# Transformer decoder layer with self-attention, cross-attention and an FP8 gated feed-forward

A Trainium2 kernel in raw Bass, and a series of changes to it. Each change is traced through the code, then its result is given.

The kernel walks one static schedule of steps; each compute engine runs the same step loop in its own block and takes its part of the jobs in `JOBS`. Attention is cut into 64 units: TensorE forms scores, VectorE takes maxima, ScalarE exponentiates into `probs`, GpSimd multiplies by the reciprocal sums, and TensorE turns the result and multiplies it by V, `LAG` steps after the scores. Projections, layer-norm transposes and the down projection rotate through three PSUM banks, while weights pass through a three-slot staging ring and are split into high and low parts or cast to FP8. Small SBUF rings carry data between engines. Counting semaphores, mostly with one increment per finished tile or unit, order readers and overwrites, together with each engine's program order.

## The inputs

The reference program's inputs, by name, type and shape:

~~~text
x: float32 [8, 112, 512]
ctx_512: float32 [8, 375, 128]
L0_attn_Wq: float32 [512, 512]
L0_attn_bq: float32 [512]
L0_attn_Wk: float32 [512, 512]
L0_attn_bk: float32 [512]
L0_attn_Wv: float32 [512, 512]
L0_attn_bv: float32 [512]
L0_attn_Wo: float32 [512, 512]
L0_attn_bo: float32 [512]
L0_xattn_Wq: float32 [512, 512]
L0_xattn_Wkv_expand: float32 [1024, 128]
L0_xattn_Wout: float32 [512, 512]
L0_ffn_w_gating: float32 [2, 512, 2048]
L0_ffn_w_linear: float32 [2048, 512]
~~~

## The kernel

This version passes the check below.

~~~python
from contextlib import ExitStack
import numpy as np
import concourse.bass as bass
from concourse import mybir
F32 = mybir.dt.float32
F32R = mybir.dt.float32r
BF16 = mybir.dt.bfloat16
F8 = mybir.dt.float8e4
ALU = mybir.AluOpType
ACT = mybir.ActivationFunctionType
AX_X = mybir.AxisListType.X
P = 128
B, S, E = 8, 112, 512
H, D = 16, 32
L = 128
F = 2048
N = B * S
NT = N // P
HALF = N // 2
CROSS_GROUPS = [slice(0, 3 * P), slice(3 * P, 5 * P), slice(5 * P, N)]
FFN_GROUPS = [slice(0, 3 * P), slice(3 * P, N)]
KT = E // P
FT = F // P
RG = P // D
UNITS = B * RG
EPS = 1e-5
MASKED = -1.0e38
STAGE = 1024
SLOTS = 3
LAG = 3
LEAD = 13
JOBS = {0: ["turn 0"], 1: ["turn 1"], 2: ["turn 2"], 3: ["turn 3"], 4: ["qk 0", "turn 4"], 5: ["qk 1"],
        6: ["qk 2", "turn 5"], 7: ["qk 3"], 8: ["qk 4", "turn 6"], 9: ["qk 5"], 10: ["qk 6"], 11: ["qk 7"], 12: ["v 0"]}
JOBS |= {LEAD + u: jobs for u, jobs in {
    0: ["v 1"], 2: ["qk 8"], 3: ["v 2"], 4: ["qk 9"], 5: ["v 3"], 6: ["qk 10"], 7: ["qk 11"],
    8: ["qk 12"], 9: ["qk 13"], 10: ["qk 14"], 11: ["v 4"], 12: ["qk 15"], 13: ["v 5"], 14: ["v 6"], 15: ["v 7"],
    16: ["wo 0"], 17: ["wo 1"], 18: ["v 8"], 19: ["turn 7", "v 9"], 20: ["wo 2"], 21: ["turn 8", "xp 0", "xp 1"],
    22: ["xp 2", "xp 3", "v 10"], 23: ["turn 9"], 24: ["wo 3"], 25: ["xp 4"], 26: ["xp 5"], 27: ["xp 6", "turn 10"],
    28: ["wo 4"], 29: ["xp 7"], 30: ["v 11"], 31: ["turn 11"],
    32: ["wo 5"], 33: ["xp 8", "xp 9"], 34: ["xp 10", "xp 11", "v 12"], 35: ["turn 12"], 36: ["wo 6"], 37: ["xp 12"],
    38: ["xp 13"], 39: ["turn 13"], 40: ["xp 14"], 41: ["xp 15"], 42: ["v 13", "xp 16"], 43: ["xp 17", "xp 18"],
    44: ["xp 19", "v 14"], 45: ["xp 20"], 46: ["xp 21"], 47: ["xp 22"], 48: ["wo 7"], 49: ["xp 23"], 50: ["v 15"],
    51: ["turn 14"], 52: ["wo 8"], 54: ["wo 9"], 55: ["turn 15"], 57: ["wo 10", "turn 16"],
    60: ["wo 11", "turn 17"],
    63: ["turn 18"], 64: ["wo 12"], 65: ["ffn 0"], 66: ["ffn 1"], 67: ["turn 19", "ffn 2"], 68: ["wo 13", "ffn 3"],
    69: ["ffn 4"], 70: ["ffn 5"], 71: ["turn 20", "ffn 6"]}.items()}
JOBS |= {LEAD + 72 + i: [f"ffn {7 + i}"] for i in range(25)}
JOBS |= {LEAD + 97 + t: [f"down {t}"] for t in range(NT)}
STEPS = max(JOBS) + 4
def jobs_at(step):
    return [(kind, int(i)) for kind, i in (job.split() for job in JOBS.get(step, []))]
IN_ORDER = [job for step in range(STEPS) for job in jobs_at(step)]
RINGED = [job for job in IN_ORDER if job[0] != "ffn"]
PIECES = [("wqk", 0), ("wqk", 1), ("wqk", 2), ("wqk", 3), ("wv", 0), ("wv", 1), ("wo", 0), ("wo", 1), ("wxkv", 0),
          ("ctx", 0), ("wxq", 0), ("wxq", 1)] + [("ffn", i) for i in range(18)] + [("wxo", 0), ("wxo", 1)]\
    + [("ffn", i) for i in range(18, 24)]
PIECE_AT = [2, 3, 4, 4, 6, 8] + [LEAD + u for u in [1, 4, 7, 14, 17, 18, *range(19, 37), 38, 39, *range(40, 46)]]
assert len(PIECE_AT) == len(PIECES)
SPLIT = [n for n, p in enumerate(PIECES) if p[0] != "ffn"]
DVE_PIECES = [n for n, p in enumerate(PIECES) if p[0] == "ffn" or n in (0, 2, 3)]
POOL_PIECES = [n for n in range(len(PIECES)) if n not in DVE_PIECES]
BO_AT = [LEAD + u for u in (2, 3, 5, 6, 8, 9, 11)]
LN1_GROUPS = [(0, 2), (2, 2), (4, 3)]
def piece_number(name, i):
    return PIECES.index((name, i))
def decoder_layer(nc, x, ctxT, wqk, bqk, wv, bv, wo, bo, wxq, wxkv, wxo, wg, wl, ident_in, ident_in16, rope_in, mask_in, out):
    with ExitStack() as stack:
        def sb(name, shape, dt):
            return stack.enter_context(nc.sbuf_tensor(name, shape, dt))
        def sem(name):
            return stack.enter_context(nc.semaphore(name))
        def over(name, shape, dt, at):
            return nc.alloc_sbuf_tensor_at(name, shape, dt, offset=at)
        xres = sb("xres", [P, NT, E], F32)
        xT_hi = sb("xT_hi", [P, KT, N], F32R)
        xT_lo = sb("xT_lo", [P, KT, N], F32R)
        qT = sb("qT", [P, KT, N], F32)
        kT = sb("kT", [P, KT, N], F32)
        v_sb = sb("v_sb", [S, B, E], F32)
        w1_at = nc.sbuf_base
        w1_hi = sb("w1_hi", [P, KT, 2 * E], F32R)
        w1_lo = sb("w1_lo", [P, KT, 2 * E], F32R)
        wg8 = over("wg8", [P, KT, 2 * F], F8, w1_at)
        wl8 = over("wl8", [P, FT, E], F8, w1_at + KT * 2 * F)
        x8T = over("x8T", [P, KT, N], F8, w1_at + KT * 2 * F + FT * E)
        w2_at = nc.sbuf_base
        w2_hi = sb("w2_hi", [P, KT, E], F32R)
        w2_lo = sb("w2_lo", [P, KT, E], F32R)
        act8 = over("act8", [P, FT, N], F8, w2_at)
        w3_hi = sb("w3_hi", [P, KT, E], F32R)
        w3_lo = sb("w3_lo", [P, KT, E], F32R)
        wxkv_hi = sb("wxkv_hi", [P, 2 * E], F32R)
        wxkv_lo = sb("wxkv_lo", [P, 2 * E], F32R)
        ctx_hi = over("ctx_hi", [P, N], F32R, w1_at + KT * 2 * F + FT * E + KT * N)
        ctx_lo = sb("ctx_lo", [P, N], F32R)
        stage = sb("stage", [P, SLOTS, STAGE], F32)
        xhat = sb("xhat", [P, 2, E], F32)
        probs = sb("probs", [P, 3, HALF], F32)
        probsT = sb("probsT", [P, 2, HALF], F32)
        rope_at = nc.sbuf_base
        biased = sb("biased", [P, 2, HALF], F32)
        swapped = sb("swapped", [P, 2, HALF], F32)
        cosined = sb("cosined", [P, 2, HALF], F32)
        gate16 = over("gate16", [P, 2, E], BF16, rope_at)
        gelu16 = over("gelu16", [P, 2, E], BF16, rope_at + 4 * E)
        up16 = over("up16", [P, 2, E], BF16, rope_at + 8 * E)
        prod16 = over("prod16", [P, 2, E], BF16, rope_at + 12 * E)
        stats = sb("stats", [P, 3 * NT, 6], F32)
        moments = sb("moments", [P, 3 * NT, 2], F32)
        rstd = sb("rstd", [P, 3 * NT], F32)
        minus_half = sb("minus_half", [P, 1], F32)
        negmax = sb("negmax", [P, 3, RG], F32)
        sums = sb("sums", [P, 3, RG], F32)
        rsums = sb("rsums", [P, 3, RG], F32)
        ident = sb("ident", [P, P], F32)
        ident16 = sb("ident16", [P, P], BF16)
        mask = sb("mask", [P, S], BF16)
        rope = sb("rope", [P, 4, S], F32)
        bqk_sb = sb("bqk_sb", [P, 2 * KT], F32)
        bv_sb = sb("bv_sb", [P, E], F32)
        bo_sb = sb("bo_sb", [P, E], F32)
        bank = [stack.enter_context(nc.psum_tensor(f"bank{i}", [P, 512], F32)) for i in range(8)]
        SCORES = bank[0:2]
        PROBS_T = bank[2]
        ATT_OUT = bank[3:5]
        LIN = bank[5:8]
        GATE, UP = bank[0:2], [bank[3], bank[2]]
        x_in = [sem(f"x_in{n}") for n in range(3)]
        ident_read = sem("ident_read")
        const_in = sem("const_in")
        bias_in = sem("bias_in")
        stage_in = [sem(f"stage_in{i}") for i in range(SLOTS)]
        hi_ready = sem("hi_ready")
        dve_piece = sem("dve_piece")
        pool_piece = sem("pool_piece")
        half_ready = sem("half_ready")
        stats_ready = sem("stats_ready")
        moments_ready = sem("moments_ready")
        var_eps_ready = sem("var_eps_ready")
        rstd_ready = sem("rstd_ready")
        xhat_ready = sem("xhat_ready")
        turned = sem("turned")
        xT_hi_ready = sem("xT_hi_ready")
        xT_lo_ready = sem("xT_lo_ready")
        x8T_ready = sem("x8T_ready")
        qk_done = sem("qk_done")
        qk_biased = sem("qk_biased")
        qk_swapped = sem("qk_swapped")
        qk_sin = sem("qk_sin")
        qk_cos = sem("qk_cos")
        qk_ready = sem("qk_ready")
        v_done = sem("v_done")
        v_ready = sem("v_ready")
        bo_added = sem("bo_added")
        scores_done = sem("scores_done")
        negmax_ready = sem("negmax_ready")
        exp_ready = sem("exp_ready")
        rsum_ready = sem("rsum_ready")
        probs_ready = sem("probs_ready")
        probs_turned = sem("probs_turned")
        probsT_ready = sem("probsT_ready")
        pv_done = sem("pv_done")
        oT_hi_ready = sem("oT_hi_ready")
        oT_lo_ready = sem("oT_lo_ready")
        rows_done = sem("rows_done")
        resid_ready = sem("resid_ready")
        xqk_done = sem("xqk_done")
        xqk_ready = sem("xqk_ready")
        gate_done = sem("gate_done")
        up_done = sem("up_done")
        gate16_ready = sem("gate16_ready")
        gelu_ready = sem("gelu_ready")
        up16_ready = sem("up16_ready")
        prod_ready = sem("prod_ready")
        act8_ready = sem("act8_ready")
        down_done = sem("down_done")
        down16_ready = sem("down16_ready")
        out_ready = sem("out_ready")
        stored = [sem(f"stored{i}") for i in range(2)]
        down16 = probsT[:].rearrange("p a n -> p (a n)").bitcast(BF16)[:, 0:2 * E].rearrange(
            "p (a n) -> p a n", a=2)
        block = stack.enter_context(nc.Block())
        def wait_piece(eng, name, i):
            n = piece_number(name, i)
            if n in DVE_PIECES:
                eng.wait_ge(dve_piece, DVE_PIECES.index(n) + 1)
            else:
                eng.wait_ge(pool_piece, POOL_PIECES.index(n) + 1)
        def wait_staged(eng, n):
            eng.wait_ge(stage_in[n % SLOTS], 16 * (n // SLOTS + 1))
        def piece_ap(n, part):
            name, i = PIECES[n]
            if name == "wqk":
                return (w1_hi, w1_lo)[part][:, i, :]
            if name in ("wv", "wxq"):
                return (w2_hi, w2_lo)[part][:, 2 * i:2 * i + 2, :]
            if name in ("wo", "wxo"):
                return (w3_hi, w3_lo)[part][:, 2 * i:2 * i + 2, :]
            if name == "wxkv":
                return (wxkv_hi, wxkv_lo)[part][:, :]
            return (ctx_hi, ctx_lo)[part][:, :]
        def staged(n, like=None):
            name = PIECES[n][0]
            width = N if name == "ctx" else STAGE
            raw = stage[:, n % SLOTS, 0:width]
            return raw.rearrange("p (k n) -> p k n", k=2) if name in ("wv", "wxq", "wo", "wxo") else raw
        def source(n):
            name, i = PIECES[n]
            if name == "wqk":
                return wqk[i * P:(i + 1) * P, :]
            if name in ("wv", "wo", "wxq", "wxo"):
                w = {"wv": wv, "wo": wo, "wxq": wxq, "wxo": wxo}[name]
                return w.rearrange("(k p) n -> p k n", p=P)[:, 2 * i:2 * i + 2, :]
            if name == "wxkv":
                return wxkv[:, :]
            if name == "ctx":
                return ctxT[:, :, 0:S]
            if i < 16:
                return wg[i // 4 * P:(i // 4 + 1) * P, i % 4 * STAGE:(i % 4 + 1) * STAGE]
            return wl.rearrange("(c p) n -> p c n", p=P)[:, 2 * (i - 16):2 * (i - 16) + 2, :]
        def staged_dst(n):
            name, i = PIECES[n]
            raw = stage[:, n % SLOTS, :]
            if name == "ctx":
                return raw[:, 0:N].rearrange("p (b s) -> p b s", b=B)
            if name in ("wv", "wxq", "wo", "wxo") or (name == "ffn" and i >= 16):
                return raw.rearrange("p (k n) -> p k n", k=2)
            return raw
        def lin_bank(kind, i):
            return LIN[RINGED.index((kind, i)) % len(LIN)]
        def wait_lin_free(pe, kind, i):
            place = RINGED.index((kind, i)) - len(LIN)
            if place < 0:
                return
            kind, i = RINGED[place]
            if kind == "qk":
                pe.wait_ge(qk_biased, i + 1)
            elif kind == "v":
                pe.wait_ge(v_ready, i + 1)
            elif kind == "turn":
                if i < 2 * NT:
                    pe.wait_ge(xT_lo_ready, i + 1)
                else:
                    pe.wait_ge(x8T_ready, i - 2 * NT + 1)
            elif kind == "wo":
                pe.wait_ge(resid_ready, i + 1)
            elif kind == "xp":
                pe.wait_ge(xqk_ready, i + 1)
            else:
                pe.wait_ge(down16_ready, i + 1)
        def unit_at(step):
            return step - LEAD if 0 <= step - LEAD < 2 * UNITS else None
        @block.sync
        def _(sp):
            def load_x(n):
                first, count = LN1_GROUPS[n]
                sp.dma_start(xres[:, first:first + count, :],
                             x.rearrange("(t p) e -> p t e", p=P)[:, first:first + count, :]).then_inc(x_in[n], 16)
            def load_piece(n):
                if n >= SLOTS:
                    wait_piece(sp, *PIECES[n - SLOTS])
                sp.dma_start(staged_dst(n), source(n)).then_inc(stage_in[n % SLOTS], 16)
            load_x(0)
            load_x(1)
            sp.dma_start(ident[:], ident_in).then_inc(ident_read, 16)
            for n in range(SLOTS):
                load_piece(n)
            load_x(2)
            sp.dma_start(rope[:], rope_in).then_inc(const_in, 16)
            sp.dma_start(bqk_sb[:], bqk).then_inc(const_in, 16)
            load_piece(SLOTS)
            sp.dma_start(ident16[:], ident_in16).then_inc(const_in, 16)
            sp.dma_start(mask[0:S, :], mask_in).then_inc(const_in, 16)
            load_piece(SLOTS + 1)
            sp.dma_start(bv_sb[:], bv.rearrange("(a n) -> a n", a=1).to_broadcast([P, E])).then_inc(bias_in, 16)
            sp.dma_start(bo_sb[:], bo.rearrange("(a n) -> a n", a=1).to_broadcast([P, E])).then_inc(bias_in, 16)
            for n in range(SLOTS + 2, len(PIECES)):
                load_piece(n)
            for t in range(NT):
                sp.wait_ge(out_ready, t + 1)
                sp.dma_start(out[t * P:(t + 1) * P, :], xhat[:, t % 2, :]).then_inc(stored[t % 2], 16)
            sp.wait_ge(stored[0], 16 * (-(-NT // 2)))
            sp.wait_ge(stored[1], 16 * (NT // 2))
        def hi_of(act, n):
            wait_staged(act, n)
            name = PIECES[n][0]
            if name == "ctx":
                act.wait_ge(qk_done, 2 * 2 * KT)
            if name == "wxq":
                act.wait_ge(v_done, B)
            if name == "wxo":
                act.wait_ge(rows_done, NT)
            nc.scalar.activation(piece_ap(n, 0), staged(n), ACT.Copy).then_inc(hi_ready, 1)
        def lo_of(eng, n):
            eng.wait_ge(hi_ready, SPLIT.index(n) + 1)
            engine, signal = (nc.vector, dve_piece) if n in DVE_PIECES else (nc.gpsimd, pool_piece)
            engine.tensor_tensor(piece_ap(n, 1), staged(n), piece_ap(n, 0).bitcast(F32),
                                 ALU.subtract).then_inc(signal, 1)
        @block.gpsimd
        def _(pool):
            def rstd_of(first, count, at):
                cols = slice(first, first + count)
                pool.wait_ge(moments_ready, first + count)
                nc.gpsimd.tensor_scalar(rstd[:, cols], moments[:, cols, 1], EPS, None, ALU.add)\
                    .then_inc(var_eps_ready, 1)
                pool.wait_ge(var_eps_ready, at + 1)
                nc.gpsimd.tensor_tensor(rstd[:, cols], rstd[:, cols], minus_half[:].to_broadcast([P, count]),
                                        ALU.pow).then_inc(rstd_ready, 1)
            def cosine(i):
                pool.wait_ge(qk_biased, i + 1)
                if i >= 2:
                    pool.wait_ge(qk_ready, i - 1)
                cos = rope[:, 0 if i % (2 * KT) < KT else 2, :]
                nc.gpsimd.tensor_tensor(
                    cosined[:, i % 2, :].rearrange("p (b s) -> p b s", b=B // 2),
                    biased[:, i % 2, :].rearrange("p (b s) -> p b s", b=B // 2),
                    cos.unsqueeze(1).to_broadcast([P, B // 2, S]), ALU.mult).then_inc(qk_cos, 1)
            nc.gpsimd.memset(minus_half[:], -0.5).then_inc(half_ready, 1)
            pool.wait_ge(half_ready, 1)
            for at, (first, count) in enumerate(LN1_GROUPS):
                rstd_of(first, count, at)
            for step in range(STEPS):
                if step == 5:
                    pool.wait_ge(const_in, 16 * 4)
                if step == LEAD:
                    pool.wait_ge(bias_in, 16 * 2)
                for kind, i in jobs_at(step - 1):
                    if kind == "qk":
                        cosine(i)
                    if kind == "wo":
                        rstd_of(NT + i, 1, len(LN1_GROUPS) + i)
                g = unit_at(step - 1)
                if g is not None:
                    pool.wait_ge(rsum_ready, g + 1)
                    pr = probs[0:S, g % 3, :].rearrange("p (t k) -> p t k", t=RG)
                    nc.gpsimd.tensor_tensor(pr, pr, rsums[0:S, g % 3, :].unsqueeze(2).to_broadcast([S, RG, S]),
                                            ALU.mult).then_inc(probs_ready, 1)
                if step in BO_AT:
                    t = BO_AT.index(step)
                    pool.wait_ge(xhat_ready, t + 1)
                    nc.gpsimd.tensor_tensor(xres[:, t, :], xres[:, t, :], bo_sb[:], ALU.add).then_inc(bo_added, 1)
                for n in POOL_PIECES:
                    if PIECE_AT[n] == step:
                        lo_of(pool, n)
        @block.scalar
        def _(act):
            def turned_hi(t):
                act.wait_ge(turned, t + 1)
                src = lin_bank("turn", t)[:, :].rearrange("p (k n) -> p k n", k=KT)
                cols = slice(t % NT * P, (t % NT + 1) * P)
                nc.scalar.activation(xT_hi[:, :, cols], src, ACT.Copy).then_inc(xT_hi_ready, 1)
            def add_bias(i):
                act.wait_ge(qk_done, i + 1)
                if i >= 2:
                    act.wait_ge(qk_swapped, i - 1)
                    act.wait_ge(qk_cos, i - 1)
                m = i % (2 * KT)
                nc.scalar.activation(biased[:, i % 2, :], lin_bank("qk", i)[:, 0:HALF], ACT.Identity,
                                     bias=bqk_sb[:, m:m + 1]).then_inc(qk_biased, 1)
            def cross_qk(i):
                act.wait_ge(xqk_done, i + 1)
                group, is_q, m = CROSS_GROUPS[i // (2 * KT)], i // KT % 2, i % KT
                nc.scalar.activation((qT if is_q else kT)[:, m, group],
                                     lin_bank("xp", i)[:, 0:group.stop - group.start], ACT.Copy,
                                     scale=float(D) ** -0.5 if is_q else 1.0).then_inc(xqk_ready, 1)
            def exps(g):
                act.wait_ge(negmax_ready, g + 1)
                if g >= 3:
                    act.wait_ge(probs_turned, g - 2)
                for t in range(RG):
                    cols = slice(t * S, (t + 1) * S)
                    last = nc.scalar.activation(probs[0:S, g % 3, cols], SCORES[g % 2][0:S, cols], ACT.Exp,
                                                bias=negmax[0:S, g % 3, t:t + 1],
                                                accum_out=sums[0:S, g % 3, t:t + 1])
                last.then_inc(exp_ready, 1)
            def output_hi(g):
                act.wait_ge(pv_done, g + 1)
                b = g // RG % B
                nc.scalar.activation(xT_hi[:, :, b * S:(b + 1) * S],
                                     ATT_OUT[b % 2][:, 0:HALF].rearrange("p (r q) -> p r q", r=RG),
                                     ACT.Copy).then_inc(oT_hi_ready, 1)
            def gelu(i):
                width = FFN_GROUPS[i // FT].stop - FFN_GROUPS[i // FT].start
                act.wait_ge(gate_done, i + 1)
                if i >= 2:
                    act.wait_ge(gelu_ready, i - 1)
                nc.scalar.activation(gate16[:, i % 2, 0:width], GATE[i % 2][:, 0:width], ACT.Copy)\
                    .then_inc(gate16_ready, 1)
                act.wait_ge(gate16_ready, i + 1)
                if i >= 2:
                    act.wait_ge(prod_ready, i - 1)
                nc.scalar.activation(gelu16[:, i % 2, 0:width], gate16[:, i % 2, 0:width], ACT.Gelu_apprx_tanh)\
                    .then_inc(gelu_ready, 1)
            def down_round(t):
                act.wait_ge(down_done, t + 1)
                if t >= 2:
                    act.wait_ge(out_ready, t - 1)
                nc.scalar.activation(down16[:, t % 2, :], lin_bank("down", t)[:, :], ACT.Copy)\
                    .then_inc(down16_ready, 1)
            for step in range(STEPS):
                if step == 5:
                    act.wait_ge(const_in, 16 * 4)
                g = unit_at(step - LAG - 1)
                if g is not None and g % RG == RG - 1:
                    output_hi(g)
                for kind, i in jobs_at(step - 1):
                    if kind == "turn" and i < 2 * NT:
                        turned_hi(i)
                    if kind == "qk":
                        add_bias(i)
                    if kind == "xp":
                        cross_qk(i)
                    if kind == "ffn":
                        gelu(i)
                    if kind == "down":
                        down_round(i)
                g = unit_at(step)
                if g is not None:
                    exps(g)
                for n in SPLIT:
                    if PIECE_AT[n] == step:
                        hi_of(act, n)
        @block.vector
        def _(dve):
            swap_halves = [(i + D // 2) % D for i in range(D)]
            def stats_of(t):
                nc.vector.bn_stats(stats[:, t, :], xres[:, t % NT, :]).then_inc(stats_ready, 1)
                dve.wait_ge(stats_ready, t + 1)
                nc.vector.bn_aggr(moments[:, t, :], stats[:, t, :]).then_inc(moments_ready, 1)
            def normalise(t):
                if t < NT:
                    dve.wait_ge(rstd_ready, next(n for n, (a, c) in enumerate(LN1_GROUPS) if t < a + c) + 1)
                else:
                    dve.wait_ge(rstd_ready, len(LN1_GROUPS) + t - NT + 1)
                if t >= 2:
                    dve.wait_ge(turned, t - 1)
                nc.vector.tensor_scalar(xhat[:, t % 2, :], xres[:, t % NT, :], moments[:, t, 0:1], rstd[:, t:t + 1],
                                        ALU.subtract, ALU.mult).then_inc(xhat_ready, 1)
            def turned_lo(t):
                dve.wait_ge(xT_hi_ready, t + 1)
                cols = slice(t % NT * P, (t % NT + 1) * P)
                nc.vector.tensor_tensor(xT_lo[:, :, cols],
                                        lin_bank("turn", t)[:, :].rearrange("p (k n) -> p k n", k=KT),
                                        xT_hi[:, :, cols].bitcast(F32), ALU.subtract).then_inc(xT_lo_ready, 1)
            def turned8(t):
                dve.wait_ge(turned, t + 1)
                cols = slice(t % NT * P, (t % NT + 1) * P)
                nc.vector.tensor_copy(x8T[:, :, cols], lin_bank("turn", t)[:, :].rearrange("p (k n) -> p k n", k=KT),
                                      saturate=True).then_inc(x8T_ready, 1)
            def rotate(i):
                m, h = i % (2 * KT), i // (2 * KT)
                turned_q = swapped[:, i % 2, :]
                by_batch = turned_q.rearrange("p (b s) -> p b s", b=B // 2)
                dve.wait_ge(qk_biased, i + 1)
                if i >= 2:
                    dve.wait_ge(qk_ready, i - 1)
                nc.vector.stream_shuffle(turned_q, biased[:, i % 2, :], swap_halves).then_inc(qk_swapped, 1)
                dve.wait_ge(qk_swapped, i + 1)
                sin = rope[:, 1 if m < KT else 3, :]
                nc.vector.tensor_tensor(by_batch, by_batch, sin.unsqueeze(1).to_broadcast([P, B // 2, S]),
                                        ALU.mult).then_inc(qk_sin, 1)
                dve.wait_ge(qk_sin, i + 1)
                dve.wait_ge(qk_cos, i + 1)
                nc.vector.tensor_tensor((qT if m < KT else kT)[:, m % KT, h * HALF:(h + 1) * HALF],
                                        cosined[:, i % 2, :], turned_q, ALU.add).then_inc(qk_ready, 1)
            def v_out(i):
                dve.wait_ge(v_done, i + 1)
                src, dst = lin_bank("v", i)[0:S, :], v_sb[:, i % B, :]
                if i < B:
                    nc.vector.tensor_tensor(dst, src, bv_sb[0:S, :], ALU.add).then_inc(v_ready, 1)
                else:
                    nc.vector.tensor_copy(dst, src).then_inc(v_ready, 1)
            def residual(t):
                dve.wait_ge(rows_done, t + 1)
                if t < NT:
                    dve.wait_ge(bo_added, t + 1)
                nc.vector.tensor_tensor(xres[:, t % NT, :], lin_bank("wo", t)[:, :], xres[:, t % NT, :], ALU.add)\
                    .then_inc(resid_ready, 1)
                dve.wait_ge(resid_ready, t + 1)
                stats_of(NT + t)
            def cast8(n):
                i = PIECES[n][1]
                wait_staged(dve, n)
                if i == 0:
                    dve.wait_ge(qk_done, 2 * 2 * KT)
                if i < 16:
                    dst = wg8[:, i // 4, i % 4 * STAGE:(i % 4 + 1) * STAGE]
                    src = stage[:, n % SLOTS, :]
                else:
                    dst = wl8[:, 2 * (i - 16):2 * (i - 16) + 2, :]
                    src = stage[:, n % SLOTS, :].rearrange("p (k n) -> p k n", k=2)
                nc.vector.tensor_copy(dst, src, saturate=True).then_inc(dve_piece, 1)
            def output_lo(g):
                b = g // RG % B
                cols = slice(b * S, (b + 1) * S)
                dve.wait_ge(oT_hi_ready, g // RG + 1)
                nc.vector.tensor_tensor(xT_lo[:, :, cols], ATT_OUT[b % 2][:, 0:HALF].rearrange("p (r q) -> p r q", r=RG),
                                        xT_hi[:, :, cols].bitcast(F32), ALU.subtract).then_inc(oT_lo_ready, 1)
            def probsT_out(g):
                dve.wait_ge(probs_turned, g + 1)
                if g >= 2:
                    dve.wait_ge(pv_done, g - 1)
                nc.vector.tensor_copy(probsT[0:S, g % 2, :], PROBS_T[0:S, 0:HALF]).then_inc(probsT_ready, 1)
            def maxima(g):
                dve.wait_ge(scores_done, g + 1)
                nc.vector.tensor_reduce(negmax[0:S, g % 3, :],
                                        SCORES[g % 2][0:S, 0:HALF].rearrange("p (t k) -> p t k", t=RG),
                                        AX_X, ALU.max, negate=True).then_inc(negmax_ready, 1)
            def factors(g):
                dve.wait_ge(exp_ready, g + 1)
                if g >= 3:
                    dve.wait_ge(probs_ready, g - 2)
                nc.vector.reciprocal(rsums[0:S, g % 3, :], sums[0:S, g % 3, :]).then_inc(rsum_ready, 1)
            def up_round(i):
                width = FFN_GROUPS[i // FT].stop - FFN_GROUPS[i // FT].start
                dve.wait_ge(up_done, i + 1)
                if i >= 2:
                    dve.wait_ge(prod_ready, i - 1)
                nc.vector.tensor_copy(up16[:, i % 2, 0:width], UP[i % 2][:, 0:width]).then_inc(up16_ready, 1)
            def gated(i):
                width = FFN_GROUPS[i // FT].stop - FFN_GROUPS[i // FT].start
                dve.wait_ge(gelu_ready, i + 1)
                dve.wait_ge(up16_ready, i + 1)
                if i >= 2:
                    dve.wait_ge(act8_ready, i - 1)
                nc.vector.tensor_tensor(prod16[:, i % 2, 0:width], gelu16[:, i % 2, 0:width],
                                        up16[:, i % 2, 0:width], ALU.mult).then_inc(prod_ready, 1)
            def gated8(i):
                group = FFN_GROUPS[i // FT]
                dve.wait_ge(prod_ready, i + 1)
                nc.vector.tensor_copy(act8[:, i % FT, group], prod16[:, i % 2, 0:group.stop - group.start],
                                      saturate=True).then_inc(act8_ready, 1)
            def result(t):
                dve.wait_ge(down16_ready, t + 1)
                if t >= 2:
                    dve.wait_ge(stored[t % 2], 16 * (t // 2))
                nc.vector.tensor_tensor(xhat[:, t % 2, :], down16[:, t % 2, :], xres[:, t, :], ALU.add)\
                    .then_inc(out_ready, 1)
            def stats_of_group(n):
                dve.wait_ge(x_in[n], 16)
                for t in range(LN1_GROUPS[n][0], sum(LN1_GROUPS[n])):
                    stats_of(t)
            stats_of_group(0)
            stats_of_group(1)
            normalise(0)
            for step in range(STEPS):
                if step == 2:
                    stats_of_group(2)
                if step == 5:
                    dve.wait_ge(const_in, 16 * 4)
                if step == LEAD:
                    dve.wait_ge(bias_in, 16 * 2)
                g = unit_at(step - LAG)
                if g is not None:
                    probsT_out(g)
                g = unit_at(step - LAG - 1)
                if g is not None and g % RG == RG - 1:
                    output_lo(g)
                g = unit_at(step)
                if g is not None:
                    maxima(g)
                g = unit_at(step - 1)
                if g is not None:
                    factors(g)
                for kind, i in jobs_at(step - 1):
                    if kind == "turn":
                        turned_lo(i) if i < 2 * NT else turned8(i)
                    if kind == "qk":
                        rotate(i)
                    if kind == "v":
                        v_out(i)
                    if kind == "wo":
                        residual(i)
                    if kind == "ffn":
                        up_round(i)
                    if kind == "down":
                        result(i)
                for kind, i in jobs_at(step - 2):
                    if kind == "ffn":
                        gated(i)
                for kind, i in jobs_at(step - 3):
                    if kind == "ffn":
                        gated8(i)
                for kind, i in jobs_at(step + 1):
                    if kind == "turn":
                        normalise(i)
                for n in DVE_PIECES:
                    if PIECE_AT[n] == step:
                        cast8(n) if PIECES[n][0] == "ffn" else lo_of(dve, n)
        @block.tensor
        def _(pe):
            def product(dst, pairs):
                for k, (lh, ll, rh, rl) in enumerate(pairs):
                    nc.tensor.matmul(dst, lh, rh, start=(k == 0), stop=False)
                    nc.tensor.matmul(dst, lh, rl, start=False, stop=False)
                    last = nc.tensor.matmul(dst, ll, rh, start=False, stop=(k == len(pairs) - 1))
                return last
            def turn_tile(t):
                pe.wait_ge(xhat_ready, t + 1)
                dst = lin_bank("turn", t)
                for k in range(KT):
                    cols = slice(k * P, (k + 1) * P)
                    last = nc.tensor.transpose(dst[:, cols], xhat[:, t % 2, cols], ident[:])
                last.then_inc(turned, 1)
            def qk_projection(i):
                h, m = i // (2 * KT), i % (2 * KT)
                half, cols = slice(h * HALF, (h + 1) * HALF), slice(m * P, (m + 1) * P)
                if m == 0:
                    pe.wait_ge(xT_lo_ready, -(-(h + 1) * HALF // P))
                dst = lin_bank("qk", i)[:, 0:HALF]
                for k in range(KT):
                    if i == 0:
                        wait_piece(pe, "wqk", k)
                    nc.tensor.matmul(dst, w1_hi[:, k, cols], xT_hi[:, k, half], start=(k == 0), stop=False)
                    nc.tensor.matmul(dst, w1_hi[:, k, cols], xT_lo[:, k, half], start=False, stop=False)
                    last = nc.tensor.matmul(dst, w1_lo[:, k, cols], xT_hi[:, k, half], start=False,
                                            stop=(k == KT - 1))
                last.then_inc(qk_done, 1)
            def v_projection(i):
                rows = slice(i % B * S, (i % B + 1) * S)
                dst = lin_bank("v", i)[0:S, :]
                if i < B:
                    wait_piece(pe, "wv", 0)
                    wait_piece(pe, "wv", 1)
                    pairs = [(xT_hi[:, k, rows], xT_lo[:, k, rows], w2_hi[:, k, :], w2_lo[:, k, :])
                             for k in range(KT)]
                else:
                    wait_piece(pe, "wxkv", 0)
                    wait_piece(pe, "ctx", 0)
                    pairs = [(ctx_hi[:, rows], ctx_lo[:, rows], wxkv_hi[:, E:], wxkv_lo[:, E:])]
                product(dst, pairs).then_inc(v_done, 1)
            def output_projection(t):
                name, a = ("wo", 0) if t < NT else ("wxo", 1)
                wait_piece(pe, name, 0)
                wait_piece(pe, name, 1)
                pe.wait_ge(oT_lo_ready, B * a + min(B, -(-(t % NT + 1) * P // S)))
                rows = slice(t % NT * P, (t % NT + 1) * P)
                product(lin_bank("wo", t)[:, :],
                        [(xT_hi[:, k, rows], xT_lo[:, k, rows], w3_hi[:, k, :], w3_lo[:, k, :])
                         for k in range(KT)]).then_inc(rows_done, 1)
            def cross_projection(i):
                which, is_q, m = i // (2 * KT), i // KT % 2, i % KT
                group, cols = CROSS_GROUPS[which], slice(m * P, (m + 1) * P)
                dst = lin_bank("xp", i)[:, 0:group.stop - group.start]
                if is_q:
                    wait_piece(pe, "wxq", 0)
                    wait_piece(pe, "wxq", 1)
                    pe.wait_ge(xT_lo_ready, NT + group.stop // P)
                    pairs = [(w2_hi[:, k, cols], w2_lo[:, k, cols], xT_hi[:, k, group], xT_lo[:, k, group])
                             for k in range(KT)]
                else:
                    wait_piece(pe, "wxkv", 0)
                    wait_piece(pe, "ctx", 0)
                    pairs = [(wxkv_hi[:, cols], wxkv_lo[:, cols], ctx_hi[:, group], ctx_lo[:, group])]
                product(dst, pairs).then_inc(xqk_done, 1)
            def gate_and_up(i):
                c, group = i % FT, FFN_GROUPS[i // FT]
                width = group.stop - group.start
                if i == 0:
                    wait_piece(pe, "ffn", 15)
                    pe.wait_ge(exp_ready, 2 * UNITS)
                    pe.wait_ge(oT_lo_ready, 2 * B - 1)
                if i == 1:
                    pe.wait_ge(probsT_ready, 2 * UNITS)
                if c == 0:
                    pe.wait_ge(x8T_ready, group.stop // P)
                if i >= 2:
                    pe.wait_ge(gate16_ready, i - 1)
                for k in range(KT):
                    last = nc.tensor.matmul(GATE[i % 2][:, 0:width], wg8[:, k, c * P:(c + 1) * P], x8T[:, k, group],
                                            start=(k == 0), stop=(k == KT - 1))
                last.then_inc(gate_done, 1)
                if i >= 2:
                    pe.wait_ge(up16_ready, i - 1)
                for k in range(KT):
                    last = nc.tensor.matmul(UP[i % 2][:, 0:width], wg8[:, k, F + c * P:F + (c + 1) * P],
                                            x8T[:, k, group], start=(k == 0), stop=(k == KT - 1))
                last.then_inc(up_done, 1)
            def down_projection(t):
                if t == 0:
                    wait_piece(pe, "ffn", 23)
                group = 0 if (t + 1) * P <= FFN_GROUPS[0].stop else 1
                pe.wait_ge(act8_ready, FT * (group + 1))
                rows = slice(t * P, (t + 1) * P)
                for c in range(FT):
                    last = nc.tensor.matmul(lin_bank("down", t)[:, :], act8[:, c, rows], wl8[:, c, :],
                                            start=(c == 0), stop=(c == FT - 1))
                last.then_inc(down_done, 1)
            def scores(g):
                b, r = g // RG % B, g % RG
                if g < UNITS:
                    pe.wait_ge(qk_ready, 2 * KT * (1 if b < B // 2 else 2))
                else:
                    group = next(n for n, rows in enumerate(CROSS_GROUPS) if (b + 1) * S <= rows.stop)
                    pe.wait_ge(xqk_ready, 2 * KT * (group + 1))
                if g >= 2:
                    pe.wait_ge(exp_ready, g - 1)
                dst = SCORES[g % 2]
                nc.tensor.matmul(dst[0:S, 0:HALF], ident16[0:S, 0:S],
                                 mask[0:S, :].unsqueeze(1).to_broadcast([S, RG, S]), start=True, stop=False)
                rows, pos = slice(r * D, (r + 1) * D), slice(b * S, (b + 1) * S)
                for t in range(RG):
                    last = nc.tensor.matmul(dst[0:S, t * S:(t + 1) * S], qT[rows, t, pos], kT[rows, t, pos],
                                            start=False, stop=(t == RG - 1))
                last.then_inc(scores_done, 1)
            def turn_probs(g):
                pe.wait_ge(probs_ready, g + 1)
                if g >= 1:
                    pe.wait_ge(probsT_ready, g)
                for t in range(RG):
                    cols = slice(t * S, (t + 1) * S)
                    last = nc.tensor.transpose(PROBS_T[0:S, cols], probs[0:S, g % 3, cols], ident[0:S, 0:S])
                last.then_inc(probs_turned, 1)
            def probs_v(g):
                b, r = g // RG % B, g % RG
                pe.wait_ge(probsT_ready, g + 1)
                if r == 0:
                    pe.wait_ge(v_ready, g // RG + 1)
                    if g >= 2 * RG:
                        pe.wait_ge(oT_lo_ready, g // RG - 1)
                for t in range(RG):
                    head = RG * t + r
                    last = nc.tensor.matmul(ATT_OUT[b % 2][t * D:(t + 1) * D, r * S:(r + 1) * S],
                                            v_sb[:, b, head * D:(head + 1) * D],
                                            probsT[0:S, g % 2, t * S:(t + 1) * S], start=True, stop=True)
                last.then_inc(pv_done, 1)
            pe.wait_ge(ident_read, 16)
            for step in range(STEPS):
                if step == LEAD:
                    pe.wait_ge(const_in, 16 * 4)
                g = unit_at(step - LAG)
                if g is not None:
                    turn_probs(g)
                if unit_at(step) is not None:
                    scores(unit_at(step))
                for kind, i in jobs_at(step):
                    if kind == "ffn":
                        gate_and_up(i)
                        continue
                    wait_lin_free(pe, kind, i)
                    if kind == "turn":
                        turn_tile(i)
                    if kind == "qk":
                        qk_projection(i)
                    if kind == "v":
                        v_projection(i)
                    if kind == "wo":
                        output_projection(i)
                    if kind == "xp":
                        cross_projection(i)
                    if kind == "down":
                        down_projection(i)
                if g is not None:
                    probs_v(g)
def kernel(x, ctx_512, L0_attn_Wq, L0_attn_bq, L0_attn_Wk, L0_attn_bk, L0_attn_Wv, L0_attn_bv, L0_attn_Wo,
           L0_attn_bo, L0_xattn_Wq, L0_xattn_Wkv_expand, L0_xattn_Wout, L0_ffn_w_gating, L0_ffn_w_linear):
    import ml_dtypes
    import concourse.bacc as bacc
    from concourse.bass_utils import run_bass_kernel_spmd
    def arr(a):
        return np.asarray(a)
    order = np.arange(E).reshape(H, D // 2, 2).transpose(0, 2, 1).reshape(-1)
    rows = np.arange(E).reshape(KT, RG, D).transpose(1, 0, 2).reshape(-1)
    pos = np.arange(S, dtype=np.float32)
    theta = np.power(np.float32(10000.0), -np.arange(0, D, 2, dtype=np.float32) / np.float32(D)).astype(np.float32)
    angle = (pos[None, :] * theta[:, None]).astype(np.float32)
    cos = np.tile(np.cos(angle), (2 * RG, 1))
    sin = np.tile(np.concatenate([-np.sin(angle), np.sin(angle)]), (RG, 1))
    scale = np.float32(D ** -0.5)
    rope = np.stack([cos * scale, sin * scale, cos, sin], axis=1).astype(np.float32)
    ident = np.eye(P, dtype=np.float32)
    mask = np.where(np.arange(S)[None, :] > np.arange(S)[:, None], MASKED, 0.0).astype(ml_dtypes.bfloat16)
    feeds = {
        "x": arr(x).reshape(N, E),
        "ctxT": np.ascontiguousarray(arr(ctx_512).transpose(2, 0, 1)),
        "wqk": np.ascontiguousarray(np.concatenate([arr(L0_attn_Wq)[:, order], arr(L0_attn_Wk)[:, order]], axis=1)),
        "bqk": np.ascontiguousarray(np.concatenate([arr(L0_attn_bq)[order], arr(L0_attn_bk)[order]])
                                    .reshape(2 * KT, P).T),
        "wv": arr(L0_attn_Wv),
        "bv": arr(L0_attn_bv),
        "wo": np.ascontiguousarray(arr(L0_attn_Wo)[rows]),
        "bo": arr(L0_attn_bo),
        "wxq": np.ascontiguousarray(arr(L0_xattn_Wq).T),
        "wxkv": np.ascontiguousarray(arr(L0_xattn_Wkv_expand).T),
        "wxo": np.ascontiguousarray(arr(L0_xattn_Wout).T[rows]),
        "wg": np.ascontiguousarray(arr(L0_ffn_w_gating).transpose(1, 0, 2).reshape(E, 2 * F)),
        "wl": arr(L0_ffn_w_linear),
        "ident": ident,
        "ident16": ident.astype(ml_dtypes.bfloat16),
        "rope": rope,
        "mask": mask,
    }
    nc = bacc.Bacc("TRN2", target_bir_lowering=False, num_devices=1)
    ap = {name: nc.dram_tensor(f"in_{name}", a.shape, mybir.dt.from_np(a.dtype), kind="ExternalInput").ap()
          for name, a in feeds.items()}
    out = nc.dram_tensor("out", (N, E), F32, kind="ExternalOutput").ap()
    decoder_layer(nc, ap["x"], ap["ctxT"], ap["wqk"], ap["bqk"], ap["wv"], ap["bv"], ap["wo"], ap["bo"], ap["wxq"],
                  ap["wxkv"], ap["wxo"], ap["wg"], ap["wl"], ap["ident"], ap["ident16"], ap["rope"], ap["mask"], out)
    result = run_bass_kernel_spmd(nc, [{f"in_{name}": a for name, a in feeds.items()}], core_ids=[0])
    return result.results[0]["out"].reshape(B, S, E)
~~~

## The check

Each version is built for the chip and then run in the instruction-level simulator with its race detector on. The run must end, and the outputs must be finite and agree with the reference within bounds. A version can fail by a data race (a PSUM bank conflict among them), a semaphore race, a deadlock, NaN or inf, wrong values, a read of memory that it has not written, or a refusal by the build. The simulator fills memory that was never written with NaN and refuses most reads of bytes that still belong to an earlier tile.

## Change 1, to the kernel above

~~~diff
--- before.py
+++ after.py
@@ -27,7 +27,7 @@
 MASKED = -1.0e38
 STAGE = 1024
 SLOTS = 3
-LAG = 3
+LAG = 4
 LEAD = 13
 JOBS = {0: ["turn 0"], 1: ["turn 1"], 2: ["turn 2"], 3: ["turn 3"], 4: ["qk 0", "turn 4"], 5: ["qk 1"],
         6: ["qk 2", "turn 5"], 7: ["qk 3"], 8: ["qk 4", "turn 6"], 9: ["qk 5"], 10: ["qk 6"], 11: ["qk 7"], 12: ["v 0"]}
@@ -95,7 +95,7 @@
         ctx_lo = sb("ctx_lo", [P, N], F32R)
         stage = sb("stage", [P, SLOTS, STAGE], F32)
         xhat = sb("xhat", [P, 2, E], F32)
-        probs = sb("probs", [P, 3, HALF], F32)
+        probs = sb("probs", [P, LAG, HALF], F32)
         probsT = sb("probsT", [P, 2, HALF], F32)
         rope_at = nc.sbuf_base
         biased = sb("biased", [P, 2, HALF], F32)
@@ -105,13 +105,13 @@
         gelu16 = over("gelu16", [P, 2, E], BF16, rope_at + 4 * E)
         up16 = over("up16", [P, 2, E], BF16, rope_at + 8 * E)
         prod16 = over("prod16", [P, 2, E], BF16, rope_at + 12 * E)
-        stats = sb("stats", [P, 3 * NT, 6], F32)
+        stats = sb("stats", [P, 2, 6], F32)
         moments = sb("moments", [P, 3 * NT, 2], F32)
         rstd = sb("rstd", [P, 3 * NT], F32)
         minus_half = sb("minus_half", [P, 1], F32)
-        negmax = sb("negmax", [P, 3, RG], F32)
-        sums = sb("sums", [P, 3, RG], F32)
-        rsums = sb("rsums", [P, 3, RG], F32)
+        negmax = sb("negmax", [P, LAG, RG], F32)
+        sums = sb("sums", [P, LAG, RG], F32)
+        rsums = sb("rsums", [P, LAG, RG], F32)
         ident = sb("ident", [P, P], F32)
         ident16 = sb("ident16", [P, P], BF16)
         mask = sb("mask", [P, S], BF16)
@@ -324,17 +324,17 @@
                     pool.wait_ge(const_in, 16 * 4)
                 if step == LEAD:
                     pool.wait_ge(bias_in, 16 * 2)
+                g = unit_at(step - 1)
+                if g is not None:
+                    pool.wait_ge(rsum_ready, g + 1)
+                    pr = probs[0:S, g % LAG, :].rearrange("p (t k) -> p t k", t=RG)
+                    nc.gpsimd.tensor_tensor(pr, pr, rsums[0:S, g % LAG, :].unsqueeze(2).to_broadcast([S, RG, S]),
+                                            ALU.mult).then_inc(probs_ready, 1)
                 for kind, i in jobs_at(step - 1):
                     if kind == "qk":
                         cosine(i)
                     if kind == "wo":
                         rstd_of(NT + i, 1, len(LN1_GROUPS) + i)
-                g = unit_at(step - 1)
-                if g is not None:
-                    pool.wait_ge(rsum_ready, g + 1)
-                    pr = probs[0:S, g % 3, :].rearrange("p (t k) -> p t k", t=RG)
-                    nc.gpsimd.tensor_tensor(pr, pr, rsums[0:S, g % 3, :].unsqueeze(2).to_broadcast([S, RG, S]),
-                                            ALU.mult).then_inc(probs_ready, 1)
                 if step in BO_AT:
                     t = BO_AT.index(step)
                     pool.wait_ge(xhat_ready, t + 1)
@@ -365,13 +365,13 @@
                                      scale=float(D) ** -0.5 if is_q else 1.0).then_inc(xqk_ready, 1)
             def exps(g):
                 act.wait_ge(negmax_ready, g + 1)
-                if g >= 3:
-                    act.wait_ge(probs_turned, g - 2)
+                if g >= LAG:
+                    act.wait_ge(probs_turned, g - LAG + 1)
                 for t in range(RG):
                     cols = slice(t * S, (t + 1) * S)
-                    last = nc.scalar.activation(probs[0:S, g % 3, cols], SCORES[g % 2][0:S, cols], ACT.Exp,
-                                                bias=negmax[0:S, g % 3, t:t + 1],
-                                                accum_out=sums[0:S, g % 3, t:t + 1])
+                    last = nc.scalar.activation(probs[0:S, g % LAG, cols], SCORES[g % 2][0:S, cols], ACT.Exp,
+                                                bias=negmax[0:S, g % LAG, t:t + 1],
+                                                accum_out=sums[0:S, g % LAG, t:t + 1])
                 last.then_inc(exp_ready, 1)
             def output_hi(g):
                 act.wait_ge(pv_done, g + 1)
@@ -424,9 +424,9 @@
         def _(dve):
             swap_halves = [(i + D // 2) % D for i in range(D)]
             def stats_of(t):
-                nc.vector.bn_stats(stats[:, t, :], xres[:, t % NT, :]).then_inc(stats_ready, 1)
+                nc.vector.bn_stats(stats[:, t % 2, :], xres[:, t % NT, :]).then_inc(stats_ready, 1)
                 dve.wait_ge(stats_ready, t + 1)
-                nc.vector.bn_aggr(moments[:, t, :], stats[:, t, :]).then_inc(moments_ready, 1)
+                nc.vector.bn_aggr(moments[:, t, :], stats[:, t % 2, :]).then_inc(moments_ready, 1)
             def normalise(t):
                 if t < NT:
                     dve.wait_ge(rstd_ready, next(n for n, (a, c) in enumerate(LN1_GROUPS) if t < a + c) + 1)
@@ -503,14 +503,14 @@
                 nc.vector.tensor_copy(probsT[0:S, g % 2, :], PROBS_T[0:S, 0:HALF]).then_inc(probsT_ready, 1)
             def maxima(g):
                 dve.wait_ge(scores_done, g + 1)
-                nc.vector.tensor_reduce(negmax[0:S, g % 3, :],
+                nc.vector.tensor_reduce(negmax[0:S, g % LAG, :],
                                         SCORES[g % 2][0:S, 0:HALF].rearrange("p (t k) -> p t k", t=RG),
                                         AX_X, ALU.max, negate=True).then_inc(negmax_ready, 1)
             def factors(g):
                 dve.wait_ge(exp_ready, g + 1)
-                if g >= 3:
-                    dve.wait_ge(probs_ready, g - 2)
-                nc.vector.reciprocal(rsums[0:S, g % 3, :], sums[0:S, g % 3, :]).then_inc(rsum_ready, 1)
+                if g >= LAG:
+                    dve.wait_ge(probs_ready, g - LAG + 1)
+                nc.vector.reciprocal(rsums[0:S, g % LAG, :], sums[0:S, g % LAG, :]).then_inc(rsum_ready, 1)
             def up_round(i):
                 width = FFN_GROUPS[i // FT].stop - FFN_GROUPS[i // FT].start
                 dve.wait_ge(up_done, i + 1)
@@ -709,7 +709,7 @@
                     pe.wait_ge(probsT_ready, g)
                 for t in range(RG):
                     cols = slice(t * S, (t + 1) * S)
-                    last = nc.tensor.transpose(PROBS_T[0:S, cols], probs[0:S, g % 3, cols], ident[0:S, 0:S])
+                    last = nc.tensor.transpose(PROBS_T[0:S, cols], probs[0:S, g % LAG, cols], ident[0:S, 0:S])
                 last.then_inc(probs_turned, 1)
             def probs_v(g):
                 b, r = g // RG % B, g % RG
~~~

The change raises LAG to 4 with JOBS unchanged, sizes and indexes the attention rings by LAG, cuts stats to two slots, and moves the GpSimd softmax multiply ahead of the step's jobs. Two things are to be checked: whether exps(g) overwrites a slot of probs only after its last reader, and whether the last unit's turn_probs precedes gate_and_up(1)'s wait on probsT_ready in TensorE order.

With `LAG = 4`, `exps(g)` writes slot g % 4 of `probs`. The earlier contents belong to unit g - 4, and their last reader is `turn_probs(g - 4)`, whose final transpose raises `probs_turned` to g - 3. `act.wait_ge(probs_turned, g - LAG + 1)` waits for g - 3, so the slot is overwritten only after that read.

On TensorE, `turn_probs` serves `unit_at(step - LAG)`. Unit 63, the last of `2 * UNITS` = 64, therefore comes at step 13 + 63 + 4 = 80. `JOBS` holds `66: ["ffn 1"]`, which is step 13 + 66 = 79. There `gate_and_up(1)` meets `pe.wait_ge(probsT_ready, 2 * UNITS)`, a wait for 64, when only units 0 to 62 have been turned. The count stops at 63.

The 64th increment belongs to `probsT_out(63)` on VectorE, which waits for `probs_turned` 64. That count comes from `turn_probs(63)`, which stands behind the blocked wait in TensorE's own program. ScalarE's `gelu(1)` waits for `gate_done` 2 from the same blocked call. The circle is closed, and no engine can open it.

Verdict: it deadlocks.

Result: the version deadlocked.

~~~text
DeadlockException: Deadlock detected!
simulate(): machine quiescent with 42 timeline(s) still parked — deadlock:
  core 0 I-1031: parked on SemWait { wait: SyncWait { sync_type: semaphore, id: 145, ant_name: Some("gate_done"), wait_mode: sem_ge_imm, wait_value: Some(2), wait_reg: None }, receive_overhead_ns: 8 }
  core 0 I-1033: parked on DeviceAcquire { device: Engine { engine: Activation, component: WAIT_STAGE }, role: OTHER, parts: DeviceParts { mask: 65535, mode: 0 } }
  core 0 I-1035: parked on DeviceAcquire { device: Engine { engine: Activation, component: WAIT_STAGE }, role: OTHER, parts: DeviceParts { mask: 65535, mode: 0 } }
  core 0 I-1037: parked on DeviceAcquire { device: Engine { engine: Activation, component: WAIT_STAGE }, role: OTHER, parts: DeviceParts { mask: 65535, mode: 0 } }
[cut]
~~~

## Change 2, to the kernel above

~~~diff
--- before.py
+++ after.py
@@ -324,6 +324,12 @@
                     pool.wait_ge(const_in, 16 * 4)
                 if step == LEAD:
                     pool.wait_ge(bias_in, 16 * 2)
+                g = unit_at(step - 1)
+                if g is not None:
+                    pool.wait_ge(rsum_ready, g + 1)
+                    pr = probs[0:S, g % LAG, :].rearrange("p (t k) -> p t k", t=RG)
+                    nc.gpsimd.tensor_tensor(pr, pr, rsums[0:S, g % LAG, :].unsqueeze(2).to_broadcast([S, RG, S]),
+                                            ALU.mult).then_inc(probs_ready, 1)
                 for kind, i in jobs_at(step - 1):
                     if kind == "qk":
                         cosine(i)
~~~

The change inserts into the GpSimd step loop, ahead of its jobs, a block that waits on rsum_ready, multiplies a slot of probs by rsums and increments probs_ready. Two things are to be checked: whether each unit's slot of probs is multiplied by rsums exactly once, and whether probs_ready reaches g + 1 only when unit g's probabilities are final.

`LAG` is 3, so `g % LAG` and `g % 3` name the same slot. The inserted block stands ahead of the jobs, and the original block still stands after them; both take `g = unit_at(step - 1)`. For unit 0 this is step 14, where `jobs_at(13)` holds only "v 1", for which GpSimd issues nothing. Two in-place multiplies of `probs[0:S, 0, :]` follow each other directly. The second waits only for `rsum_ready` 1, already met by VectorE's reciprocal. The first signals through `probs_ready`, which GpSimd never waits on, so the second's read of `probs` is unordered against the first's write. The Trainium skill's page "GPSIMD Engine Reference" says completion does not hold back the next Pool instruction; its stale read concerns another core's partitions, while here each core rereads its own.

`probs_ready` also rises twice per unit and the slot ends up divided by the sum twice, which is wrong on a chip too. `turn_probs(1)` waits for 2, a count that unit 0 alone supplies. That release needs the second multiply, so the data race comes first.

Verdict: it fails with a data race.

Result: the version failed with a data race.

~~~text
RaceCondition: Single-core race (core 0)
READ(probs) without proper synchronization with prior op WRITE(probs) which is Pool instruction #24, but this READ is only synchronized with Pool instructions through #23.
Prior Instruction I-207 :  PL TensorTensor wait:S[rsum_ready]>=1 out=[dt.float32@probs_set:[[1344, 112], [1, 448]]] in=[dt.float32@probs_set:[[1344, 112], [1, 448]], dt.float32@rsums_set:[[12, 112], [1, 4], [0, 112]]] op=AluOpType.mult  update:S[probs_ready]++1
Current Instruction I-209 :  PL TensorTensor wait:S[rsum_ready]>=1 out=[dt.float32@probs_set:[[1344, 112], [1, 448]]] in=[dt.float32@probs_set:[[1344, 112], [1, 448]], dt.float32@rsums_set:[[12, 112], [1, 4], [0, 112]]] op=AluOpType.mult  update:S[probs_ready]++1
~~~

## Change 3, to the kernel above

~~~diff
--- before.py
+++ after.py
@@ -424,9 +424,9 @@
         def _(dve):
             swap_halves = [(i + D // 2) % D for i in range(D)]
             def stats_of(t):
-                nc.vector.bn_stats(stats[:, t, :], xres[:, t % NT, :]).then_inc(stats_ready, 1)
+                nc.vector.bn_stats(stats[:, t % 2, :], xres[:, t % NT, :]).then_inc(stats_ready, 1)
                 dve.wait_ge(stats_ready, t + 1)
-                nc.vector.bn_aggr(moments[:, t, :], stats[:, t, :]).then_inc(moments_ready, 1)
+                nc.vector.bn_aggr(moments[:, t, :], stats[:, t % 2, :]).then_inc(moments_ready, 1)
             def normalise(t):
                 if t < NT:
                     dve.wait_ge(rstd_ready, next(n for n, (a, c) in enumerate(LN1_GROUPS) if t < a + c) + 1)
~~~

The change makes stats_of write and read stats at slot t % 2 instead of slot t, with the allocation of stats left as it was. Two things are to be checked: whether bn_aggr(t) reads its slot of stats only after bn_stats(t) has completed, and whether bn_stats(t) rewrites that slot only after the bn_aggr two tiles earlier has read it.

`stats_of` runs on VectorE for t = 0 to 20 in order: 0 to 6 from `stats_of_group`, then 7 to 20 from `residual`. Each `bn_stats` adds one to `stats_ready`, so `dve.wait_ge(stats_ready, t + 1)` opens only when `bn_stats(t)` has completed. `bn_aggr(t)` follows that wait and reads the slot t % 2 that this `bn_stats` wrote. The read after write thus has the semaphore that a same-engine pair needs.

For the rewrite, take t = 2. The program order is `bn_aggr(0)`, `bn_stats(1)`, a wait for `stats_ready` 2, `bn_aggr(1)`, `bn_stats(2)`. Only `bn_aggr(0)` reads the first contents of slot 0. The wait requires `bn_stats(1)` to have completed, and the Trainium skill's page "PSUM — Partial Sum Buffer" calls VectorE's queue strict FIFO, so `bn_aggr(0)`, ahead of it in the same pipe, has read its six values per partition by then. Slot 0 is therefore free when `bn_stats(2)` writes it, and the same order holds for every later t. Slots 0 and 1 lie within the 21 allocated, and `moments` keeps each tile's result in its own column.

Verdict: it passes the check.

Result: the version passed the check.
